# A change to a kernel

A Trainium2 kernel in raw Bass. Each change is traced through the code before it is run; then its result is given, and at the end why.

## The inputs

From the reference program:

~~~python
kernel_name = 'mk_adaln_ffn_d1_seqx_r2_032373'
_drawn_inputs = setup_inputs
def setup_inputs(seed: int=0):
    np.random.seed(seed)
    _w = jnp.asarray
    def _rec_inputs():
        import jax
        import jax.numpy as jnp
        _rk = jax.random.key(seed)
        x = -0.000125 + 0.9999 * jax.random.normal(jax.random.fold_in(_rk, 1), (2, 2048, 512), jnp.float32)
        _lenS = 2048 - jax.random.randint(jax.random.fold_in(_rk, 7), (2,), 0, max(1, 2048 // 4) + 1, jnp.int32)
        _lenS2 = 2048 - jax.random.randint(jax.random.fold_in(_rk, 8), (2,), 0, max(1, 2048 // 4) + 1, jnp.int32)
        cond_1024 = jax.random.uniform(jax.random.fold_in(_rk, 11), (2, 512), jnp.float32, 0.0, 0.999927)
        return (x, cond_1024)
    x, cond_1024 = _rec_inputs()
    def _L0_cond_setup():
        import jax, jax.numpy as jnp
        import numpy as np
        DT = 0.001
        key = jax.random.key(seed)
        k1, k2 = jax.random.split(key)
        inputs = jax.random.normal(k1, (16, 1024, 512), dtype=jnp.float32)
        initial_state = jax.random.uniform(k2, (16, 512), dtype=jnp.float32)
        return {'inputs': inputs, 'initial_state': initial_state}
    _L0_cond_all = _L0_cond_setup()
    _L0_cond_in = {k: v for k, v in _L0_cond_all.items() if k in ()}
    del _L0_cond_all
    def _L0_ffn_setup():
        import jax, jax.numpy as jnp
        import numpy as np
        B, S, D = (4, 1024, 512)
        N_EXPERTS, EXPERT_SIZE = (16, 128)
        WIDTH = N_EXPERTS * EXPERT_SIZE
        key = jax.random.key(seed)
        k_x, k_w1, k_w2, k_g = jax.random.split(key, 4)
        x = jax.random.normal(k_x, (B, S, D), dtype=jnp.float32)
        w1 = jax.random.normal(k_w1, (D, WIDTH), dtype=jnp.float32) / np.sqrt(D).astype(np.float32)
        b1 = jnp.zeros((WIDTH,), dtype=jnp.float32)
        w2 = jax.random.normal(k_w2, (WIDTH, D), dtype=jnp.float32) / np.sqrt(WIDTH).astype(np.float32)
        b2 = jnp.zeros((D,), dtype=jnp.float32)
        return {'x': x, 'w1': w1, 'b1': b1, 'w2': w2, 'b2': b2}
    _L0_ffn_all = _L0_ffn_setup()
    _L0_ffn_in = {k: v for k, v in _L0_ffn_all.items() if k in ('w1', 'b1', 'w2', 'b2')}
    del _L0_ffn_all
    return {'x': x, 'cond_1024': cond_1024, 'L0_ffn_w1': _L0_ffn_in['w1'], 'L0_ffn_b1': _L0_ffn_in['b1'], 'L0_ffn_w2': _L0_ffn_in['w2'], 'L0_ffn_b2': _L0_ffn_in['b2']}
def setup_inputs(seed=0):
    import zlib
    import numpy as np
    out = dict(_drawn_inputs(seed))
    spreads = {'L0_ffn_b1': (0.0, 0.8), 'L0_ffn_b2': (0.0, 0.8)}
    factors = {}
    for name, (base, spread) in spreads.items():
        noise = np.random.default_rng([zlib.crc32(name.encode()), seed]).standard_normal(out[name].shape)
        drawn = base * np.exp(spread * noise) if base else spread * noise
        out[name] = jnp.asarray(drawn.astype(out[name].dtype))
    for name, factor in factors.items():
        out[name] = (out[name] * factor).astype(out[name].dtype)
    return out
~~~

## The kernel

This version passes the check below. Parts that the changes do not touch are left out, as marked.

~~~python
from contextlib import ExitStack
import numpy as np
import concourse.bass as bass
from concourse import mybir
ALU = mybir.AluOpType
ACT = mybir.ActivationFunctionType
AXIS = mybir.AxisListType
F32 = mybir.dt.float32
BF16 = mybir.dt.bfloat16
I32 = mybir.dt.int32
P = 128
DT = 0.001
PER_DT = float(np.float32(1.0 / float(np.float32(DT))))
def spike_ffn(nc, x, x_turned, cond, cond_cols, w1, w1_turned, w2_rows, b1_cols, b2, out):
    B, S, D = x.shape
    F = w1.shape[1]
    BLK = S // P
    DC = D // P
    FC = F // P
    NE = B * DC
    ROWS = B * S
    XQ = 4
    TQ = BLK // XQ
    XH = 8
    TH = BLK // XH
    WQ = 4
    W1_GROUPS = ((0, 1), (1, 3), (3, 5), (5, 7), (7, 9), (9, 11), (11, 13), (13, 16))
    W2_GROUPS = ((0, 1), (1, 3), (3, 6), (6, 9), (9, 12), (12, 14), (14, 16))
    WARM = 8
    BY_HAND = 11
    FAR = 4.0 * ROWS
    NEVER = 1.0e30
    assert BLK == 16 and D == 512 and B == 2 and F == 2048
    x_blk = x.rearrange("b (p t) d -> b p t d", t=BLK)
    out_blk = out.rearrange("b (p t) d -> b p t d", t=BLK)
    out_rows = out.rearrange("b s d -> (b s) d")
    x_rows = x.rearrange("b s d -> (b s) d")
    x_sixteen = x_turned.rearrange("b d (k t) -> (b d k) t", t=BLK)
    def piece(q):
        return slice(q * TQ, (q + 1) * TQ)
    with ExitStack() as ctx:
        def sb(name, shape, dt=F32):
            return ctx.enter_context(nc.sbuf_tensor(name, shape, dt))
        def sem(name):
            return ctx.enter_context(nc.semaphore(name))
        def psum(name, banks=1):
            return ctx.enter_context(nc.psum_tensor(name, [P, banks * 512], F32))
        x_sb = [sb(f"x_sb{b}", [P, BLK, D]) for b in range(B)]
        table_hidden = sb("table_hidden", [P, FC, D])
        w2_sb = sb("w2_sb", [P, FC, D])
        w1_sb = sb("w1_sb", [P, DC, F])
        total_two = sb("total_two", [P, TH, D])
        total = [sb(f"total{b}", [P, D]) for b in range(B)]
        block_sum = sb("block_sum", [P, B, DC, P + 1])
        under = [sb(f"under{b}", [P, DC, P]) for b in range(B)]
        idle_part = sb("idle_part", [P, D])
        idle_row = sb("idle_row", [P, D])
        b2_row = sb("b2_row", [P, D])
        block_hot = [sb(f"block_hot{b}", [P, DC, P], BF16) for b in range(B)]
        block_hot_t = [sb(f"block_hot_t{b}", [P, DC, P], BF16) for b in range(B)]
        token_under = sb("token_under", [P, NE, BLK + 1], BF16)
        token_hot = sb("token_hot", [P, NE, BLK], BF16)
        many = [sb(f"many{b}", [P, BLK]) for b in range(B)]
        many_run = [sb(f"many_run{b}", [P, BLK], BF16) for b in range(B)]
        grid = [sb(f"grid{b}", [P, 2 * BLK], BF16) for b in range(B)]
        member_run = [sb(f"member_run{b}", [P, DC], BF16) for b in range(B)]
        place_hot = [sb(f"place_hot{b}", [P, DC, P], BF16) for b in range(B)]
        facts_high = sb("facts_high", [P, NE, 3], BF16)
        facts_low = sb("facts_low", [P, NE, 3], BF16)
        w1_at = [sb(f"w1_at{b}", [P, 1], I32) for b in range(B)]
        place_fact = [sb(f"place_fact{b}", [P, 2]) for b in range(B)]
        place_slot = [sb(f"place_slot{b}", [P, P]) for b in range(B)]
        spk_t = sb("spk_t", [P, DC, P])
        ident = sb("ident", [P, P])
        ident_b = sb("ident_b", [P, P], BF16)
        ones_b = sb("ones_b", [P, P], BF16)
        upper_b = sb("upper_b", [P, P], BF16)
        up_to = sb("up_to", [P, P])
        ones = sb("ones", [P, P])
        token_keep = sb("token_keep", [P, DC * BLK], BF16)
        b1_col = sb("b1_col", [P, FC])
        relu_b1 = sb("relu_b1", [P, FC])
        minus_relu_b1 = sb("minus_relu_b1", [P, FC])
        start_c = sb("start_c", [P, NE])
        goal = sb("goal", [P, 2, NE])
        half_ulp = sb("half_ulp", [P, 2, NE])
        start_t = sb("start_t", [P, 2, NE])
        below = sb("below", [P, 2, NE])
        theta_p = sb("theta_p", [P, 2, NE])
        theta_q = sb("theta_q", [P, 2, NE])
        theta_c = sb("theta_c", [P, 2, NE])
        theta = sb("theta", [P, 2, NE])
        theta_sum = sb("theta_sum", [P, 2, NE])
        part_i = sb("part_i", [P, 1], I32)
        name_i = sb("name_i", [P, P + 1], I32)
        name_f = sb("name_f", [P, P + 1])
        block_name = name_f[:, 0:P]
        slot_name = name_f[:, 1:P + 1]
        sixteen_i = sb("sixteen_i", [P, NE], I32)
        sixteen_f = sb("sixteen_f", [P, NE])
        blocks_under = sb("blocks_under", [P, NE])
        sum_at = sb("sum_at", [P, NE])
        sixteen_at = sb("sixteen_at", [P, NE], I32)
        rates = sb("rates", [P, NE, BLK])
        climb = sb("climb", [P, NE, BLK])
        slot_part = sb("slot_part", [P, DC, BLK])
        count_part = sb("count_part", [P, NE, BLK])
        met = sb("met", [P, NE])
        is_member = sb("is_member", [P, NE])
        place = sb("place", [P, NE])
        row_at = sb("row_at", [P, NE])
        not_single = sb("not_single", [P, NE])
        to_single = sb("to_single", [P, NE], I32)
        none_far = sb("none_far", [P, 1])
        from_general = sb("from_general", [P, 1], I32)
        general_x = sb("general_x", [P, D])
# ... lines 117 to 182 left out
        first_columns_ready = sem("first_columns_ready")
        table_hidden_ready = sem("table_hidden_ready")
        table_summed = sem("table_summed")
        table_rows_ready = sem("table_rows_ready")
        totals_ready = sem("totals_ready")
        totals_summed = sem("totals_summed")
        blocks_compared = sem("blocks_compared")
        sums_ready = sem("sums_ready")
        idle_part_cleared = sem("idle_part_cleared")
        b2_first_in = sem("b2_first_in")
        idle_part_ready = sem("idle_part_ready")
        idle_term_ready = sem("idle_term_ready")
        idle_hand_ready = sem("idle_hand_ready")
        sixteen_listed = sem("sixteen_listed")
        sixteen_got = [sem(f"sixteen_got{b}") for b in range(B)]
        token_ready = sem("token_ready")
        blocks_picked = sem("blocks_picked")
        blocks_turned = sem("blocks_turned")
        blocks_copied = sem("blocks_copied")
        tokens_counted = sem("tokens_counted")
        general_run = sem("general_run")
        general_before = sem("general_before")
        general_numbered = sem("general_numbered")
        given_back = sem("given_back")
        members_counted = sem("members_counted")
        members_before = sem("members_before")
        places_ready = sem("places_ready")
        places_summed = sem("places_summed")
        places_listed = sem("places_listed")
        slots_placed = sem("slots_placed")
        rows_summed = sem("rows_summed")
        singles_listed = sem("singles_listed")
        general_listed = sem("general_listed")
        general_got = sem("general_got")
        odd_ready = sem("odd_ready")
        checks_summed = sem("checks_summed")
        redo_ready = sem("redo_ready")
        idle_summed = sem("idle_summed")
        idle_copied = sem("idle_copied")
        idle_added = [[sem(f"idle_added{b}_{q}") for q in range(XQ)] for b in range(B)]
        idle_stored = [sem(f"idle_stored{b}") for b in range(B)]
        hidden_summed = sem("hidden_summed")
        hidden_ready = sem("hidden_ready")
        out_summed = sem("out_summed")
        row_ready = sem("row_ready")
        singles_scattered = sem("singles_scattered")
        general_scattered = sem("general_scattered")
        again_init_in = sem("again_init_in")
        again_turned = sem("again_turned")
        again_at_ready = sem("again_at_ready")
        again_got = sem("again_got")
        again_spk_ready = sem("again_spk_ready")
        again_spk_turned = sem("again_spk_turned")
        again_spk_copied = sem("again_spk_copied")
        again_hidden_summed = sem("again_hidden_summed")
        again_hidden_ready = sem("again_hidden_ready")
        again_out_summed = sem("again_out_summed")
        again_row_ready = sem("again_row_ready")
        again_scattered = sem("again_scattered")
        passed = sem("passed")
        loop_step = sem("loop_step")
        def over(ap, n):
            return ap.rearrange("p (t o) -> p t o", o=1).to_broadcast([P, ap.shape[1], n])
        def along(ap, m):
            return ap.rearrange("p (o k) -> p o k", o=1).to_broadcast([P, m, ap.shape[1]])
        def own(b):
            return slice(b * DC, (b + 1) * DC)
        w1_group = [g for g, (begin, end) in enumerate(W1_GROUPS) for _ in range(begin, end)]
        w2_group = [g for g, (begin, end) in enumerate(W2_GROUPS) for _ in range(begin, end)]
        def redo_count(eng):
            return eng.value_load(redo_i[0:1, 0:1], min_val=1, max_val=BLK + 1)
        block = ctx.enter_context(nc.Block())
        @block.sync
        def _(sp):
            def load_w1_turned(g):
                begin, end = W1_GROUPS[g]
                sp.dma_start(table_hidden[:, begin:end, :], w1_turned[:, begin:end, :]).then_inc(w1_turned_in[g], 16)
            def load_w2(g):
                begin, end = W2_GROUPS[g]
                sp.dma_start(w2_sb[:, begin:end, :], w2_rows[:, begin:end, :]).then_inc(w2_in[g], 16)
            def load_x(h):
                b, half = h // XH, h % XH
                tokens = slice(half * TH, (half + 1) * TH)
                sp.dma_start(x_sb[b][:, tokens, :], x_blk[b, :, tokens, :]).then_inc(x_in[b][half], 16)
            def store_idle(b, q):
                sp.wait_ge(idle_added[b][q], 1)
                sp.dma_start(out_blk[b, :, piece(q), :], x_sb[b][:, piece(q), :]).then_inc(idle_stored[b], 16)
            load_w1_turned(0)
            load_w2(0)
            load_w1_turned(1)
            load_w2(1)
            sp.dma_start(start_c[:, :], cond_cols).then_inc(start_in, 16)
            load_w2(2)
            load_w1_turned(2)
            for g in range(3, 7):
                load_w2(g)
            for g, begin, end in ((3, 0, 2), (4, 2, 7), (5, 7, 12)):
                for h in range(begin, end):
                    load_x(h)
                load_w1_turned(g)
            for h in range(12, 16):
                load_x(h)
            load_w1_turned(6)
            load_w1_turned(7)
            sp.dma_start(b2_row[:, :], b2.rearrange("(o d) -> o d", o=1).to_broadcast([P, D])).then_inc(b2_in, 16)
            for b in range(B):
                for q in range(XQ):
                    store_idle(b, q)
            for b in range(B):
                sp.wait_ge(idle_stored[b], 16 * XQ)
            sp.wait_ge(singles_scattered, 16 * NE)
            sp.wait_ge(general_scattered, 16)
        @block.gpsimd
        def _(pool):
            steps = [0]
            def chain(ins):
                steps[0] += 1
                ins.then_inc(pool_step, 1)
                pool.wait_ge(pool_step, steps[0])
            chain(pool.memset(ones[:, :], 1.0))
            pool.sem_inc(ones_ready, 1)
            chain(pool.memset(ident[:, :], 0.0))
            chain(pool.memset(ident_b[:, :], 0.0))
            chain(pool.memset(ones_b[:, :], 1.0))
            pool.iota(part_i[:, :], pattern=[[1, 1]], base=0, channel_multiplier=1).then_inc(const_ready, 1)
            pool.iota(name_i[:, :], pattern=[[1, P + 1]], base=0, channel_multiplier=0).then_inc(const_ready, 1)
            pool.iota(sixteen_i[:, :], pattern=[[P * P, NE]], base=0, channel_multiplier=P).then_inc(const_ready, 1)
            pool.affine_select(out=up_to[:, :], in_=ones[:, :], compare_op=ALU.is_ge, fill=0.0, base=0,
                               pattern=[[1, P]], channel_multiplier=-1).then_inc(const_ready, 1)
            pool.wait_ge(first_columns_ready, 1)
            pool.affine_select(out=ident[:, :], in_=ident[:, :], compare_op=ALU.not_equal, fill=1.0, base=0,
                               pattern=[[-1, P]], channel_multiplier=1).then_inc(const_ready, 1)
            pool.affine_select(out=ident_b[:, :], in_=ident_b[:, :], compare_op=ALU.not_equal, fill=1.0, base=0,
                               pattern=[[-1, P]], channel_multiplier=1).then_inc(const_ready, 1)
            pool.affine_select(out=upper_b[:, :], in_=ones_b[:, :], compare_op=ALU.is_gt, fill=0.0, base=0,
                               pattern=[[1, P]], channel_multiplier=-1).then_inc(const_ready, 1)
            def rise_levels():
                pool.wait_ge(goals_ready, 1)
                pool.wait_ge(start_in, 16)
                chain(pool.tensor_copy(start_t[:, :, :], along(start_c[:, :], 2)))
                chain(pool.tensor_tensor(below[:, :, :], start_t[:, :, :], goal[:, :, :], ALU.subtract))
                chain(pool.tensor_tensor(below[:, :, :], below[:, :, :], half_ulp[:, :, :], ALU.add))
                chain(pool.tensor_scalar(theta_p[:, :, :], below[:, :, :], -(1.0 - 2.0 ** -24), None, ALU.mult))
                chain(pool.tensor_scalar(theta_q[:, :, :], below[:, :, :], -1.0, None, ALU.mult))
                chain(pool.tensor_scalar(theta[:, :, :], theta_q[:, :, :], 2.0 ** -24 * (1 + 2.0 ** -10), None, ALU.mult))
                chain(pool.tensor_tensor(theta[:, :, :], theta[:, :, :], theta_q[:, :, :], ALU.add))
                for guess in (theta_q, theta_p):
                    chain(pool.tensor_tensor(theta_c[:, :, :], guess[:, :, :], start_t[:, :, :], ALU.add))
                    chain(pool.tensor_tensor(theta_c[:, :, :], theta_c[:, :, :], goal[:, :, :], ALU.subtract))
                    chain(pool.tensor_scalar(theta_c[:, :, :], theta_c[:, :, :], 0.0, None, ALU.is_ge))
                    chain(pool.tensor_tensor(guess[:, :, :], guess[:, :, :], theta_c[:, :, :], ALU.mult))
                    chain(pool.tensor_scalar(theta_c[:, :, :], theta_c[:, :, :], -1.0, 1.0, ALU.mult, ALU.add))
                    chain(pool.tensor_tensor(theta[:, :, :], theta[:, :, :], theta_c[:, :, :], ALU.mult))
                    chain(pool.tensor_tensor(theta[:, :, :], theta[:, :, :], guess[:, :, :], ALU.add))
                chain(pool.tensor_scalar(theta_sum[:, :, :], theta[:, :, :], PER_DT, None, ALU.mult))
                chain(pool.tensor_scalar(theta_c[:, 0, :], theta[:, 0, :], 0.0, NEVER, ALU.is_le, ALU.mult))
                chain(pool.tensor_tensor(theta_sum[:, 0, :], theta_sum[:, 0, :], theta_c[:, 0, :], ALU.add))
            def names():
                pool.wait_ge(const_ready, 3)
                chain(pool.tensor_copy(name_f[:, :], name_i[:, :]))
                chain(pool.tensor_copy(facts_low[:, :, 0:1].rearrange("p e o -> p (e o)"), part_i[:, :].to_broadcast([P, NE])))
                chain(pool.tensor_copy(sixteen_f[:, :], sixteen_i[:, :]))
            rise_levels()
            names()
            pool.sem_inc(levels_ready, 1)
            for k in range(1, FC - BY_HAND):
                pool.wait_ge(idle_term_ready, k + 1)
                chain(pool.tensor_tensor(idle_term[0], idle_term[0], idle_term[k], ALU.add))
            pool.wait_ge(idle_hand_ready, 1)
            pool.tensor_tensor(idle_part[:, :], idle_part[:, :], idle_term[0], ALU.add).then_inc(idle_part_ready, 1)
            last_row = pool.to_reg(ROWS - 1)
            def get_sixteens(b):
                pool.wait_ge(sixteen_listed, b + 1)
                for c in range(DC):
                    col = b * DC + c
                    pool.indirect_dma_start(out=rates[:, col, :], out_offset=None, in_=x_sixteen,
                                            in_offset=bass.IndirectOffsetOnAxis(ap=sixteen_at[:, col:col + 1], axis=0)
                                            ).then_inc(sixteen_got[b], 16)
            def get_w1(b):
                pool.wait_ge(places_listed, b + 1)
                pool.indirect_dma_start(out=w1_got_rows[b], out_offset=None, in_=w1,
                                        in_offset=bass.IndirectOffsetOnAxis(ap=w1_at[b][:, :], axis=0)
                                        ).then_inc(w1_got[b], 16)
            def add_row(to, row):
                pool.indirect_dma_start(out=out_rows, out_offset=bass.IndirectOffsetOnAxis(ap=to, axis=0),
                                        in_=row, in_offset=None, bounds_check=last_row, oob_is_err=False,
                                        compute_op=ALU.add).then_inc(singles_scattered, 16)
            def add_idle(b, begin, end):
                for t in range(begin, end):
                    pool.wait_ge(x_summed[b], t // TH + 1)
                    last = pool.tensor_tensor(x_sb[b][:, t, :], x_sb[b][:, t, :], idle_row[:, :], ALU.add)
                    if t % TQ == TQ - 1:
                        last.then_inc(idle_added[b][t // TQ], 1)
            pool.wait_ge(idle_copied, 1)
            add_idle(0, 0, 6)
            get_sixteens(0)
            add_idle(0, 6, 12)
            get_sixteens(1)
            get_w1(0)
            get_w1(1)
            pool.wait_ge(general_listed, 1)
            pool.indirect_dma_start(out=general_x[:, :], out_offset=None, in_=x_rows,
                                    in_offset=bass.IndirectOffsetOnAxis(ap=from_general[:, :], axis=0)
                                    ).then_inc(general_got, 16)
            add_idle(1, 12, 16)
            pool.wait_ge(singles_listed, 1)
            for b in range(B):
                pool.wait_ge(idle_stored[b], 16 * XQ)
                for c in range(DC):
                    col = b * DC + c
                    pool.wait_ge(table_rows_ready, c + 1)
                    add_row(to_single[:, col:col + 1], table_row[c])
            pool.wait_ge(redo_ready, 1)
            redo = redo_count(pool)
            pool.wait_ge(row_ready, 1)
            pool.indirect_dma_start(out=out_rows, out_offset=bass.IndirectOffsetOnAxis(ap=to_general[:, :], axis=0),
                                    in_=new_row, in_offset=None, bounds_check=last_row, oob_is_err=False
                                    ).then_inc(general_scattered, 16)
            with pool.If(redo > 1):
                pool.wait_ge(singles_scattered, 16 * NE)
                pool.wait_ge(general_scattered, 16)
                pool.dma_start(w1_sb[:, :, :], w1.rearrange("(c p) f -> p c f", p=P)).then_inc(w1_in, 16)
                pool.dma_start(own_init, cond.rearrange("(o b) d -> o b d", o=1).to_broadcast([P, B, D])).then_inc(
                    again_init_in, 16)
                for b in range(B):
                    with pool.Fori(1, redo) as tile:
                        pool.wait_ge(again_at_ready, tile + b * BLK)
                        pool.sem_inc(passed, 1)
                        pool.indirect_dma_start(out=own_x, out_offset=None, in_=x_rows,
                                                in_offset=bass.IndirectOffsetOnAxis(ap=own_at_i[:, :], axis=0)
                                                ).then_inc(again_got, 16)
                        pool.wait_ge(again_row_ready, tile + b * BLK)
                        pool.sem_inc(passed, 1)
                        pool.indirect_dma_start(out=out_rows,
                                                out_offset=bass.IndirectOffsetOnAxis(ap=own_at_i[:, :], axis=0),
                                                in_=own_row, in_offset=None, bounds_check=last_row,
                                                oob_is_err=False).then_inc(again_scattered, 16)
                        pool.wait_ge(again_scattered, tile * 16 + b * BLK * 16)
                        pool.sem_inc(passed, 1)
                    pool.sem_inc(passed, 1)
                pool.sem_inc(passed, 1)
        @block.scalar
        def _(act):
            steps = [0]
            def chain(ins):
                steps[0] += 1
                ins.then_inc(act_step, 1)
                act.wait_ge(act_step, steps[0])
            act.dma_start(b1_col[:, :], b1_cols).then_inc(b1_in, 16)
            def table_chunk(m, part):
                act.wait_ge(w1_turned_in[w1_group[m]], 16)
                weights = table_hidden[:, m, part]
                chain(act.activation(weights, weights, ACT.Relu, bias=b1_col[:, m:m + 1], scale=PER_DT))
                act.activation(weights, weights, ACT.Identity, bias=minus_relu_b1[:, m:m + 1]).then_inc(table_hidden_ready, 1)
            def idle_product(k):
                m = BY_HAND + k
                act.wait_ge(w2_in[w2_group[m]], 16)
                act.activation(idle_term[k], w2_sb[:, m, :], ACT.Copy, scale=relu_b1[:, m:m + 1]).then_inc(idle_term_ready, 1)
            def copy_blocks(b):
                act.wait_ge(blocks_turned, b + 1)
                act.activation(block_hot_t[b][:, :, :], ps_small[:, :].rearrange("p (c k) -> p c k", c=DC),
                               ACT.Copy).then_inc(blocks_copied, 1)
            def copy_sums(b):
                act.wait_ge(blocks_compared, b + 1)
                act.activation(block_sum[:, b, :, 1:P + 1], ps_turn[:, :].rearrange("p (c k) -> p c k", c=DC),
                               ACT.Copy).then_inc(sums_ready, 1)
            act.wait_ge(idle_part_cleared, 1)
            act.dma_start(idle_part[0:1, :], b2.rearrange("(o d) -> o d", o=1)).then_inc(b2_first_in, 16)
            act.wait_ge(b1_in, 16)
            act.activation(relu_b1[:, :], b1_col[:, :], ACT.Relu).then_inc(relu_b1_ready, 1)
            act.wait_ge(b1_ready, 1)
            for c in range(1, DC):
                table_chunk(0, slice(c * P, (c + 1) * P))
            for half in range(2):
                table_chunk(1, slice(half * 2 * P, (half + 1) * 2 * P))
            for m in range(2, FC):
                table_chunk(m, slice(0, D))
                if 2 <= m <= 4:
                    for k in range(max(0, 2 * m - 5), 2 * m - 3):
                        idle_product(k)
                if m == 6:
                    act.wait_ge(idle_summed, 1)
# ... lines 465 to 473 left out
            def relu_hidden(m, summed, count, ready):
                act.wait_ge(summed, count)
                act.activation(hidden[m], ps_hidden[m % 2][:, 0:P], ACT.Relu,
                               bias=b1_col[:, m:m + 1], scale=PER_DT).then_inc(ready, 1)
# ... lines 478 to 498 left out
        def _(dve):
            steps = [0]
            def chain(ins):
                steps[0] += 1
                ins.then_inc(dve_step, 1)
                dve.wait_ge(dve_step, steps[0])
# ... lines 505 to 519 left out
            def first_columns():
                dve.wait_ge(b1_in, 16)
                dve.tensor_scalar(minus_relu_b1[:, :], b1_col[:, :], -1.0, 0.0, ALU.mult, ALU.min).then_inc(b1_ready, 1)
                dve.wait_ge(w1_turned_in[0], 16)
                weights = table_hidden[:, 0, 0:P]
                chain(dve.tensor_scalar(weights, weights, PER_DT, b1_col[:, 0:1], ALU.mult, ALU.add))
                dve.wait_ge(b1_ready, 1)
                dve.tensor_scalar(weights, weights, 0.0, minus_relu_b1[:, 0:1], ALU.max, ALU.add).then_inc(
                    first_columns_ready, 1)
            def idle_by_hand(m):
                if m == 0:
                    dve.wait_ge(relu_b1_ready, 1)
                    dve.wait_ge(b2_first_in, 16)
                dve.wait_ge(w2_in[w2_group[m]], 16)
                step = dve.scalar_tensor_tensor(out=ps_idle[:, :] if m < BY_HAND - 1 else idle_part[:, :],
                                                in0=w2_sb[:, m, :], scalar=relu_b1[:, m:m + 1],
                                                in1=ps_idle[:, :] if m > 0 else idle_part[:, :], op0=ALU.mult, op1=ALU.add)
                if m < BY_HAND - 1:
                    chain(step)
                else:
                    step.then_inc(idle_hand_ready, 1)
            def block_totals(b, begin, end):
# ... lines 542 to 544 left out
                for h in range(begin, end):
                    dve.wait_ge(x_in[b][h], 16)
                    tokens = x_sb[b][:, h * TH:(h + 1) * TH, :]
                    if h == 0:
                        step = dve.tensor_scalar(sums, tokens, 0.0, None, ALU.max)
                    else:
                        step = dve.scalar_tensor_tensor(out=sums if h < XH - 1 else total_two[:, :, :], in0=tokens, scalar=0.0,
                                                        in1=sums, op0=ALU.max, op1=ALU.add)
                    step.then_inc(x_summed[b], 1)
# ... lines 554 to 557 left out
            def find_blocks(b):
                mine = own(b)
                dve.wait_ge(levels_ready, 1)
                dve.wait_ge(totals_summed, b + 1)
                chain(dve.tensor_tensor(under[b][:, :, :], ps_turn[:, :].rearrange("p (c k) -> p c k", c=DC),
                                        over(theta_sum[:, 0, mine], P), ALU.is_lt))
                dve.sem_inc(blocks_compared, 1)
                chain(dve.tensor_reduce(blocks_under[:, mine], under[b][:, :, :], AXIS.X, ALU.add))
                dve.scalar_tensor_tensor(out=sixteen_at[:, mine], in0=blocks_under[:, mine], scalar=float(P - 1),
                                         in1=sixteen_f[:, mine], op0=ALU.min, op1=ALU.add).then_inc(sixteen_listed, 1)
            def find_sums(b):
                mine = own(b)
                dve.wait_ge(sums_ready, b + 1)
                chain(dve.scalar_tensor_tensor(out=under[b][:, :, :], in0=under[b][:, :, :], scalar=DT,
                                               in1=block_sum[:, b, :, 1:P + 1], op0=ALU.mult, op1=ALU.mult))
                chain(dve.tensor_reduce(sum_at[:, mine], under[b][:, :, :], AXIS.X, ALU.max))
            def pick_blocks(b):
                dve.tensor_tensor(block_hot[b][:, :, :], over(blocks_under[:, own(b)], P), along(block_name, DC),
                                  ALU.is_equal).then_inc(blocks_picked, 1)
                chain(dve.tensor_scalar(facts_high[:, own(b), 2:3].rearrange("p e o -> p (e o)"), blocks_under[:, own(b)],
                                        float(BLK), float(b * S), ALU.mult, ALU.add))
# ... lines 579 to 591 left out
            def find_general(b):
                dve.wait_ge(tokens_counted, b + 1)
                chain(dve.tensor_scalar(many[b][:, :], ps_counts[b], 1.5, None, ALU.is_gt))
                chain(dve.tensor_tensor_scan(many_run[b][:, :], ones[:, 0:BLK], many[b][:, :], 0.0, ALU.mult, ALU.add))
                chain(dve.tensor_copy(grid[b][:, BLK:2 * BLK], ps_counts[b]))
                dve.sem_inc(general_run, 1)
            def number_general(b):
                dve.wait_ge(general_before, b + 1)
                chain(dve.scalar_tensor_tensor(out=grid[b][:, 0:BLK], in0=many_run[b][:, :], scalar=ps_before[b],
                                               in1=many[b][:, :], op0=ALU.add, op1=ALU.mult))
                dve.sem_inc(general_numbered, 1)
            def find_slots(b):
                mine = own(b)
                dve.wait_ge(given_back, b + 1)
                chain(dve.tensor_tensor(slot_part[:, :, :], ps_back[:, mine, 0:BLK], token_hot[:, mine, :], ALU.mult))
                with nc.allow_low_precision(reason="whole numbers that the type holds"):
                    chain(dve.tensor_reduce(facts_high[:, mine, 1:2].rearrange("p e o -> p (e o)"), slot_part[:, :, :],
                                            AXIS.X, ALU.add))
            def count_members(b):
                mine = own(b)
                chain(dve.tensor_scalar(is_member[:, mine], facts_high[:, mine, 1:2].rearrange("p e o -> p (e o)"), 0.5, None,
                                        ALU.is_gt))
                chain(dve.tensor_tensor_scan(member_run[b][:, :], ones[:, 0:DC], is_member[:, mine], 0.0, ALU.mult, ALU.add))
                dve.sem_inc(members_counted, 1)
                with nc.allow_low_precision(reason="whole numbers that the type holds"):
                    chain(dve.tensor_reduce(facts_low[:, mine, 2:3].rearrange("p e o -> p (e o)"),
                                            token_under[:, mine, 1:BLK], AXIS.X, ALU.add))
            def place_members(b):
                mine = own(b)
                dve.wait_ge(members_before, b + 1)
                chain(dve.scalar_tensor_tensor(out=place[:, mine], in0=member_run[b][:, :], scalar=ps_members[b],
                                               in1=is_member[:, mine], op0=ALU.add, op1=ALU.mult))
                chain(dve.tensor_tensor(place_hot[b][:, :, :], over(place[:, mine], P), along(slot_name, DC), ALU.is_equal))
                dve.sem_inc(places_ready, 1)
            def list_places(b):
                dve.wait_ge(places_summed, b + 1)
                dve.tensor_copy(w1_at[b][:, :], ps_places[b][:, 0:1]).then_inc(places_listed, 1)
                dve.tensor_copy(place_fact[b][:, 1:2], ps_places[b][:, 2:3])
                dve.tensor_scalar(place_slot[b][:, :], slot_name, ps_places[b][:, 1:2], None, ALU.is_equal).then_inc(
                    slots_placed, 1)
            def list_singles():
                chain(dve.tensor_tensor(count_part[:, :, :], ps_back[:, :, BLK:2 * BLK], token_hot[:, :, :], ALU.mult))
                chain(dve.tensor_reduce(met[:, :], count_part[:, :, :], AXIS.X, ALU.add))
                chain(dve.tensor_tensor(row_at[:, :], facts_high[:, :, 2:3].rearrange("p e o -> p (e o)"),
                                        facts_low[:, :, 2:3].rearrange("p e o -> p (e o)"), ALU.add))
                chain(dve.tensor_scalar(not_single[:, :], met[:, :], 1.0, FAR, ALU.not_equal, ALU.mult))
                dve.tensor_tensor(to_single[:, :], row_at[:, :], not_single[:, :], ALU.add).then_inc(singles_listed, 1)
            def find_odd():
                dve.tensor_tensor(over_two[:, :].rearrange("p (b c) -> p b c", b=B), block_sum[:, :, :, P],
                                  theta_sum[:, 1, :].rearrange("p (b c) -> p b c", b=B), ALU.is_ge)
                chain(dve.tensor_scalar(under_zero[:, :], start_c[:, :], 0.0, float(2 * P), ALU.is_lt, ALU.mult))
                chain(dve.scalar_tensor_tensor(out=over_two[:, :], in0=over_two[:, :], scalar=float(2 * P), in1=under_zero[:, :],
                                               op0=ALU.mult, op1=ALU.add))
                chain(dve.tensor_reduce(checks[:, 3:4], over_two[:, :], AXIS.X, ALU.add))
            def count_crowd():
                chain(dve.tensor_tensor(checks[:, 0:1], many_run[0][:, BLK - 1:BLK], many_run[1][:, BLK - 1:BLK], ALU.add))
                for b in range(B):
                    chain(dve.tensor_copy(checks[:, b + 1:b + 2], member_run[b][:, DC - 1:DC]))
                dve.sem_inc(odd_ready, 1)
            def list_general():
                dve.wait_ge(rows_summed, 1)
                chain(dve.tensor_scalar(slot_count[:, :], ps_rows[:, 0:1], 1.0, None, ALU.max))
                chain(dve.reciprocal(slot_count[:, :], slot_count[:, :]))
                chain(dve.tensor_scalar(slot_row[:, :], ps_rows[:, 1:2], slot_count[:, 0:1], None, ALU.mult))
                chain(dve.tensor_scalar(none_far[:, :], ps_rows[:, 0:1], 0.5, FAR, ALU.is_lt, ALU.mult))
                dve.tensor_copy(from_general[:, :], slot_row[:, :])
                dve.tensor_tensor(to_general[:, :], slot_row[:, :], none_far[:, :], ALU.add).then_inc(general_listed, 1)
            def judge():
                dve.wait_ge(checks_summed, 1)
                chain(dve.tensor_scalar(crowd[:, :], ps_checks[:, 0:4], P + 0.5, float(BLK), ALU.is_gt, ALU.mult))
                chain(dve.tensor_reduce(redo_f[:, :], crowd[:, :], AXIS.X, ALU.max))
                dve.tensor_scalar(redo_i[:, :], redo_f[:, :], 1.0, None, ALU.add).then_inc(redo_ready, 1)
            def add_idle(b, begin, end):
                dve.wait_ge(idle_copied, 1)
                tokens = x_sb[b][:, begin:end, :]
                last = dve.tensor_tensor(tokens, tokens, along(ps_idle[:, :], end - begin), ALU.add)
                if end % TQ == 0:
                    last.then_inc(idle_added[b][end // TQ - 1], 1)
            first_columns()
            for m in range(BY_HAND):
                idle_by_hand(m)
            block_totals(0, 0, XH)
            block_totals(1, 0, 2)
            find_blocks(0)
            block_totals(1, 2, 6)
            find_sums(0)
            block_totals(1, 6, XH)
            pick_blocks(0)
            find_blocks(1)
            find_tokens(0)
            pick_blocks(1)
            find_general(0)
            find_sums(1)
            number_general(0)
            find_slots(0)
            count_members(0)
            place_members(0)
            find_tokens(1)
            list_places(0)
            find_general(1)
            number_general(1)
            find_odd()
            find_slots(1)
            count_members(1)
            place_members(1)
            list_places(1)
            add_idle(0, 12, 16)
            list_singles()
            count_crowd()
            list_general()
            add_idle(1, 0, 4)
            add_idle(1, 4, 8)
            add_idle(1, 8, 12)
            judge()
            dve.wait_ge(general_got, 16)
            dve.wait_ge(b2_in, 16)
            chain(dve.tensor_tensor(general_x[:, :], general_x[:, :], b2_row[:, :], ALU.add))
            dve.wait_ge(out_summed, 1)
            dve.tensor_tensor(new_row, ps_out[:, :], general_x[:, :], ALU.add).then_inc(row_ready, 1)
            def loop_chain(ins):
                ins.then_inc(loop_step, 1)
                dve.wait_ge(loop_step, 1)
                dve.sem_clear(loop_step)
            def round_down(to, sums):
                loop_chain(dve.tensor_copy(own_near, sums))
                loop_chain(dve.tensor_tensor(to, own_near, sums, ALU.is_gt))
                loop_chain(dve.tensor_tensor(to, own_near, to, ALU.subtract))
            def again_spikes(b, tile):
                dve.sem_inc(again_at_ready, 1)
                dve.wait_ge(again_got, tile * 16 + b * BLK * 16)
                loop_chain(dve.tensor_scalar(own_rate, own_x, 0.0, DT, ALU.max, ALU.mult))
                loop_chain(dve.tensor_tensor(own_run, own_run, own_rate, ALU.add))
                loop_chain(dve.tensor_tensor(own_rate, own_run, own_before, ALU.add))
                loop_chain(dve.tensor_tensor(own_rate, own_rate, own_init[:, b, :], ALU.add))
                round_down(own_floor, own_rate)
                loop_chain(dve.tensor_tensor(own_floor, own_floor, end_floor, ALU.min))
                loop_chain(dve.tensor_tensor(own_rate, end_floor, own_floor, ALU.subtract))
                loop_chain(dve.scalar_tensor_tensor(out=own_floor, in0=own_rate, scalar=is_last[:, 0:1], in1=own_floor,
                                                    op0=ALU.mult, op1=ALU.add))
                loop_chain(dve.tensor_tensor(own_spk, own_floor, old_floor, ALU.subtract))
                dve.sem_inc(again_spk_ready, 1)
                loop_chain(dve.tensor_copy(old_floor, own_floor))
                loop_chain(dve.tensor_scalar(own_token[:, :], own_token[:, :], 1.0, None, ALU.add))
                loop_chain(dve.tensor_scalar(is_last[:, :], own_token[:, :], BLK - 1.0, None, ALU.is_equal))
                dve.wait_ge(again_out_summed, tile + b * BLK)
                loop_chain(dve.tensor_tensor(own_row, ps_out[:, :], b2_row[:, :], ALU.add))
                loop_chain(dve.tensor_tensor(own_row, own_row, own_x, ALU.add))
                dve.sem_inc(again_row_ready, 1)
                dve.wait_ge(again_scattered, tile * 16 + b * BLK * 16)
                loop_chain(dve.tensor_scalar(own_at[:, :], own_at[:, :], 1.0, None, ALU.add))
                loop_chain(dve.tensor_copy(own_at_i[:, :], own_at[:, :]))
            dve.wait_ge(redo_ready, 1)
            redo = redo_count(dve)
            for b in range(B):
                dve.wait_ge(idle_stored[b], 16 * XQ)
            with dve.If(redo > 1):
                dve.wait_ge(again_init_in, 16)
                for b in range(B):
                    dve.wait_ge(again_turned, b + 1)
                    loop_chain(dve.tensor_scalar(own_before, ps_turn[:, :], DT, None, ALU.mult))
                    loop_chain(dve.tensor_scalar(own_after, ps_met[:, :], DT, None, ALU.mult))
                    loop_chain(dve.tensor_tensor(own_rate, own_before, own_init[:, b, :], ALU.add))
                    round_down(old_floor, own_rate)
                    loop_chain(dve.tensor_tensor(own_rate, own_after, own_init[:, b, :], ALU.add))
                    round_down(end_floor, own_rate)
                    loop_chain(dve.memset(own_run, 0.0))
                    loop_chain(dve.memset(own_token[:, :], 0.0))
                    loop_chain(dve.memset(is_last[:, :], 0.0))
                    loop_chain(dve.tensor_scalar(own_at[:, :], part_i[:, :], float(BLK), float(b * S), ALU.mult, ALU.add))
                    loop_chain(dve.tensor_copy(own_at_i[:, :], own_at[:, :]))
                    with dve.Fori(1, redo) as tile:
                        again_spikes(b, tile)
                    dve.sem_inc(passed, 1)
                dve.sem_inc(passed, 1)
            dve.sem_inc(passed, 1)
        @block.tensor
        def _(pe):
            def parts_ready(m, end):
                if m == 0:
                    return end - 1
                return DC - 1 + (end + 1) // 2 if m == 1 else DC + m
            def table_part(m, begin, end):
                if m == 0 and end == 1:
                    pe.wait_ge(first_columns_ready, 1)
                else:
                    pe.wait_ge(table_hidden_ready, parts_ready(m, end))
                pe.wait_ge(w2_in[w2_group[m]], 16)
                for c in range(begin, end):
                    last = pe.matmul(ps_table[c][:, :], table_hidden[:, m, c * P:(c + 1) * P], w2_sb[:, m, :],
                                     start=(m == 0), stop=(m == FC - 1))
                if end == DC:
                    last.then_inc(table_summed, 1)
            def table_chunk(m):
                table_part(m, 0, DC)
            def sum_idle():
                pe.wait_ge(idle_part_ready, 1)
                pe.matmul(ps_idle[:, :], ones[:, :], idle_part[:, :], start=True, stop=True).then_inc(idle_summed, 1)
            def sum_totals(b):
                pe.wait_ge(totals_ready, b + 1)
                if b > 0:
                    pe.wait_ge(sums_ready, b)
                else:
                    pe.wait_ge(const_ready, 4)
                for c in range(DC):
                    last = pe.matmul(ps_turn[:, c * P:(c + 1) * P], total[b][:, c * P:(c + 1) * P], up_to[:, :],
                                     start=True, stop=True)
                last.then_inc(totals_summed, 1)
            def turn_blocks(b):
                pe.wait_ge(blocks_picked, b + 1)
                if b == 0:
                    pe.wait_ge(const_ready, 6)
                else:
                    pe.wait_ge(blocks_copied, b)
                for c in range(DC):
                    last = pe.matmul(ps_small[:, c * P:(c + 1) * P], block_hot[b][:, c, :], ident_b[:, :], start=True, stop=True)
                last.then_inc(blocks_turned, 1)
            def count_tokens(b):
                pe.wait_ge(token_ready, b + 1)
                for c in range(DC):
                    last = pe.matmul(ps_counts[b], block_hot[b][:, c, :], token_hot[:, b * DC + c, :],
                                     start=(c == 0), stop=(c == DC - 1))
                last.then_inc(tokens_counted, 1)
            def count_before(b):
                pe.wait_ge(general_run, b + 1)
                pe.wait_ge(const_ready, 7)
                last = pe.matmul(ps_before[b], upper_b[:, :], many_run[b][:, BLK - 1:BLK], start=True, stop=(b == 0))
                if b > 0:
                    last = pe.matmul(ps_before[b], ones_b[:, :], many_run[0][:, BLK - 1:BLK], start=False, stop=True)
                last.then_inc(general_before, 1)
            def give_back(b):
                pe.wait_ge(general_numbered, b + 1)
                pe.wait_ge(blocks_copied, b + 1)
                for c in range(DC):
                    last = pe.matmul(ps_back[:, b * DC + c, :], block_hot_t[b][:, c, :], grid[b][:, :], start=True, stop=True)
                last.then_inc(given_back, 1)
            def count_members(b):
                pe.wait_ge(members_counted, b + 1)
                pe.wait_ge(sums_ready, B)
                pe.matmul(ps_members[b], upper_b[:, :], member_run[b][:, DC - 1:DC], start=True, stop=True).then_inc(
                    members_before, 1)
            def sum_places(b):
                pe.wait_ge(places_ready, b + 1)
                for facts in (facts_high, facts_low):
                    for c in range(DC):
                        last = pe.matmul(ps_places[b], place_hot[b][:, c, :], facts[:, b * DC + c, :],
                                         start=(facts is facts_high and c == 0), stop=(facts is facts_low and c == DC - 1))
                last.then_inc(places_summed, 1)
            def sum_rows():
                pe.wait_ge(slots_placed, B)
                for b in range(B):
                    last = pe.matmul(ps_rows, place_slot[b][:, :], place_fact[b][:, :], start=(b == 0), stop=(b == B - 1))
                last.then_inc(rows_summed, 1)
            def general_first(m):
                if m >= 2:
                    pe.wait_ge(hidden_ready, m - 1)
                for b in range(B):
                    last = pe.matmul(ps_hidden[m % 2][:, 0:P], w1_got_rows[b][:, m * P:(m + 1) * P], place_slot[b][:, :],
                                     start=(b == 0), stop=(b == B - 1))
                last.then_inc(hidden_summed, 1)
            def general_second(m):
                if m == 0:
                    pe.wait_ge(table_rows_ready, 1)
                pe.wait_ge(hidden_ready, m + 1)
                last = pe.matmul(ps_out[:, :], hidden[m], w2_sb[:, m, :], start=(m == 0), stop=(m == FC - 1))
                if m == FC - 1:
                    last.then_inc(out_summed, 1)
            def sum_checks():
                pe.wait_ge(odd_ready, 1)
                pe.wait_ge(table_rows_ready, DC)
                pe.matmul(ps_checks[:, 0:4], ones[:, :], checks[:, :], start=True, stop=True).then_inc(checks_summed, 1)
            def first_layer(ready, base):
                for m in range(FC):
                    if m >= 2:
                        pe.wait_ge(ready, base + m - 1)
                    for c in range(DC):
                        last = pe.matmul(ps_hidden[m % 2][:, 0:P], w1_sb[:, c, m * P:(m + 1) * P],
                                         spk_t[:, c, :], start=(c == 0), stop=(c == DC - 1))
                    yield last
            def second_layer(ready, base):
                for m in range(FC):
                    pe.wait_ge(ready, base + m + 1)
                    last = pe.matmul(ps_out[:, :], hidden[m], w2_sb[:, m, :], start=(m == 0), stop=(m == FC - 1))
                return last
# ... lines 875 to 959 left out
def kernel(**inputs):
# ... lines 961 to 965 left out
    B, S, D = x.shape
# ... lines 967 to 978 left out
    for name, value in layouts.items():
        a = np.ascontiguousarray(value)
        arrays[f"in_{name}"] = a
        args.append(nc.dram_tensor(f"in_{name}", a.shape, mybir.dt.from_np(a.dtype), kind="ExternalInput").ap())
    out = nc.dram_tensor("out", (B, S, D), mybir.dt.float32, kind="ExternalOutput").ap()
# ... lines 984 to 987 left out
~~~

## The check

Each version is built for the chip and then run in the instruction-level simulator with its race detector on. The run must end, and the outputs must be finite and agree with the reference within bounds. A version can fail by a data race, a semaphore race, a deadlock, NaN or inf, wrong values, a read of memory that it has not written, or a refusal by the build. The simulator fills memory that was never written with NaN and refuses most reads of bytes that still belong to an earlier tile.

## Change 1, to the kernel above

~~~diff
--- before.py
+++ after.py
@@ -28,6 +28,7 @@
     W2_GROUPS = ((0, 1), (1, 3), (3, 6), (6, 9), (9, 12), (12, 14), (14, 16))
     WARM = 8
     BY_HAND = 11
+    EARLY = 10
     FAR = 4.0 * ROWS
     NEVER = 1.0e30
     assert BLK == 16 and D == 512 and B == 2 and F == 2048
@@ -265,7 +266,7 @@
                 tokens = slice(half * TH, (half + 1) * TH)
                 sp.dma_start(x_sb[b][:, tokens, :], x_blk[b, :, tokens, :]).then_inc(x_in[b][half], 16)
             def store_idle(b, q):
-                sp.wait_ge(idle_added[b][q], 1)
+                sp.wait_ge(idle_added[b][q], 2 if b == 0 and q == EARLY // TQ else 1)
                 sp.dma_start(out_blk[b, :, piece(q), :], x_sb[b][:, piece(q), :]).then_inc(idle_stored[b], 16)
             load_w1_turned(0)
             load_w2(0)
@@ -371,12 +372,12 @@
                 for t in range(begin, end):
                     pool.wait_ge(x_summed[b], t // TH + 1)
                     last = pool.tensor_tensor(x_sb[b][:, t, :], x_sb[b][:, t, :], idle_row[:, :], ALU.add)
-                    if t % TQ == TQ - 1:
+                    if t % TQ == TQ - 1 or (b == 0 and t == EARLY - 1):
                         last.then_inc(idle_added[b][t // TQ], 1)
             pool.wait_ge(idle_copied, 1)
             add_idle(0, 0, 6)
             get_sixteens(0)
-            add_idle(0, 6, 12)
+            add_idle(0, 6, EARLY)
             get_sixteens(1)
             get_w1(0)
             get_w1(1)
@@ -695,10 +696,11 @@
             count_members(1)
             place_members(1)
             list_places(1)
-            add_idle(0, 12, 16)
             list_singles()
             count_crowd()
             list_general()
+            add_idle(0, EARLY, 12)
+            add_idle(0, 12, 16)
             add_idle(1, 0, 4)
             add_idle(1, 4, 8)
             add_idle(1, 8, 12)
~~~

### Trace

1. Hunks in order.
 - `EARLY = 10` is a new Python constant.
 - `store_idle`: the wait on `idle_added[0][2]` rises from 1 to 2 (10 // 4 = 2); the others stay 1.
 - Pool `add_idle`: an extra increment at b = 0, t = 9, on `idle_added[0][2]`.
 - Pool range (0, 6, 12) becomes (0, 6, 10), touching `x_sb[0]` tokens 10 and 11, and `get_sixteens(1)` comes sooner.
 - Vector: `add_idle(0, 12, 16)` moves behind `list_general()`, with `add_idle(0, 10, 12)` before it. Both read `ps_idle` and write `x_sb[0]`.

2. Coverage of `x_sb[0]`. Pool handles t = 0..5, then 6..9. Vector handles 10..11, then 12..15. All sixteen tokens get the idle term exactly once. For b = 1, Vector does 0..11 and Pool 12..15, as before. No token is doubled or missed.

3. Increments by hand. Pool at t = 3 raises [0][0], at t = 7 raises [0][1], at t = 9 raises [0][2] (9 // 4 = 2). The call (1, 12, 16) raises only [1][3] at t = 15, since the new clause needs b == 0. Vector `add_idle(0, 10, 12)`: 12 % 4 == 0, so [12 // 4 - 1] = [2] rises; (0, 12, 16) raises [3]. Totals: [0][2] reaches 2, every other reaches 1.

4. Can the wait for 2 be met by one side only? Exactly two increments exist, one from each engine, and both are required. Pool's rides on t = 9 and Vector's on its own add. Neither is reused or cleared. The Trainium skill's PSUM page says an increment attached to an engine instruction fires on completion.

5. Does Pool's t = 9 increment also cover t = 8? Both adds work on the same partitions, and the GPSIMD page gives each core its own 16 partitions, taking the next instruction after finishing its share. An instruction completes only when all eight cores have drained. Each core has therefore finished t = 8 before t = 9, and the increment covers both.

6. Do Pool and Vector meet in memory? Pool writes tokens 8 and 9, Vector 10 and 11, in separate 512-element rows of `x_sb[0]`. The store of `piece(2)` reads 8..11 after both increments. Pool's adds at 8 and 9 wait for `x_summed[0]` at 5, raised by the Vector reads of those tokens.

7. What did the moved call carry? It held `dve.wait_ge(idle_copied, 1)`, which `list_singles`, `count_crowd` and `list_general` now precede. Their inputs: `ps_back`, finished under `given_back` 2 in `find_slots(1)`; `token_hot`, `facts_high` and `facts_low`, chained; `many_run` and `member_run`, chained; `ps_rows`, under `rows_summed`. None is `ps_idle` or `idle_row`. Both moved adds still perform the wait themselves before reading `ps_idle`.

8. Is there a new same-engine hazard at the junctions? `list_places(1)` ends with unchained writes to `w1_at`, `place_fact`, `place_slot`; `list_singles` reads none of them. `list_general` ends with `from_general` and `to_general`; the idle adds read neither. `list_singles` ends in `to_single`, which `count_crowd` does not read. Shape: `along(ps_idle[:, :], 2)` is [P, 2, 512], matching `tokens`, with one PSUM input, legal on Vector.

9. PSUM banks. `list_singles` now reads `ps_back` right after `slots_placed`, close to `sum_rows` writing `ps_rows`. Do they share a bank? The allocation lies in lines 117 to 182, left out. In the earlier order nothing made `list_singles` wait for `rows_summed` either: the interposed add delayed it without ordering it. The change removes distance, not an edge, so a check by ordering sees the same pair; a check by simulated time could differ if the bank is shared. This remains a residual risk. The reads of `ps_idle` now join those of `add_idle(1, ...)`, which already overlapped the same general-path matmuls.

10. Deadlock. Sync now blocks on [0][2] until Vector passes `list_general`, which needs `rows_summed`, hence `slots_placed`. All loads, `b2_row` included, are issued before the first store. Pool needs `general_listed` before it waits on `idle_stored`, and Vector raises it before the adds. Vector's `idle_stored` waits come after `new_row`. No printed engine waits for an idle store ahead of `sum_rows`; PE's calling order is left out, but its printed helpers hold no `idle_stored` wait.

11. Pool's earlier `get_sixteens(1)`, `get_w1(0)` and `get_w1(1)` keep their waits on `sixteen_listed` and `places_listed`. Those are raised by Vector without help from Pool's removed two adds.

12. Weighing. Counts, coverage and waits agree. The riskiest new access is the store of `piece(2)` fed by two engines, closed by the wait for 2 in `store_idle`. The unseen bank layout of step 9 is the remaining doubt. The forecast is a pass.

Verdict before the run: it passes the check (chance of passing: 91 in 100).

### Result

The version passed the check. It also gave the right result on a Trainium2 chip.

## Why change 1 passed

A near version failed with a data race:

~~~text
RaceCondition: Single-core race (core 0)
READ(x_sb0) without proper synchronization with prior op WRITE(x_sb0) which is Pool instruction #61, but this READ is only synchronized with Pool instructions through #60. The current op is SDMA packets on HWDGE queue of SP (qSPDynamicHW) engines 0,1,2,3,4,5,6,7,8,9,10,11,12,13,14,15 (#35 on engine 0).
Prior Instruction I-233 :  PL TensorTensor wait:S[x_summed0]>=5 out=[dt.float32@x_sb0_set+4096:[[8192, 128], [1, 512]]] in=[dt.float32@x_sb0_set+4096:[[8192, 128], [1, 512]], dt.float32@idle_row_set:[[512, 128], [1, 512]]] op=AluOpType.add 
[cut]
~~~

From that version to this one:

~~~diff
--- before.py
+++ after.py
@@ -29,4 +29,5 @@
     WARM = 8
     BY_HAND = 11
+    EARLY = 10
     FAR = 4.0 * ROWS
     NEVER = 1.0e30
@@ -266,5 +267,5 @@
                 sp.dma_start(x_sb[b][:, tokens, :], x_blk[b, :, tokens, :]).then_inc(x_in[b][half], 16)
             def store_idle(b, q):
-                sp.wait_ge(idle_added[b][q], 1)
+                sp.wait_ge(idle_added[b][q], 2 if b == 0 and q == EARLY // TQ else 1)
                 sp.dma_start(out_blk[b, :, piece(q), :], x_sb[b][:, piece(q), :]).then_inc(idle_stored[b], 16)
             load_w1_turned(0)
@@ -372,10 +373,10 @@
                     pool.wait_ge(x_summed[b], t // TH + 1)
                     last = pool.tensor_tensor(x_sb[b][:, t, :], x_sb[b][:, t, :], idle_row[:, :], ALU.add)
-                    if t % TQ == TQ - 1:
+                    if t % TQ == TQ - 1 or (b == 0 and t == EARLY - 1):
                         last.then_inc(idle_added[b][t // TQ], 1)
             pool.wait_ge(idle_copied, 1)
             add_idle(0, 0, 6)
             get_sixteens(0)
-            add_idle(0, 6, 10)
+            add_idle(0, 6, EARLY)
             get_sixteens(1)
             get_w1(0)
@@ -699,5 +700,5 @@
             count_crowd()
             list_general()
-            add_idle(0, 10, 12)
+            add_idle(0, EARLY, 12)
             add_idle(0, 12, 16)
             add_idle(1, 0, 4)
~~~

The store of `piece(2)` of `x_sb[0]` covers tokens 8 to 11, and two engines now finish it: Pool adds tokens 8 and 9, Vector adds 10 and 11. The easiest break is a store that hears from only one of them.

In the near version `store_idle` waited for 1. Pool raised a semaphore only at `t % TQ == TQ - 1`, so t = 9 raised nothing, and Vector's increment under `end % TQ == 0` met the wait alone. The message fits. Pool #61 writes at offset 4096 = 8 × 512, token 8, with `S[x_summed0]>=5` = 8 // 2 + 1. The SP read was ordered only through #60. #60 is likely token 7, whose increment on `idle_added[0][1]` the previous store awaits.

Here `or (b == 0 and t == EARLY - 1)` adds Pool's increment on `idle_added[0][2]`, and `2 if b == 0 and q == EARLY // TQ else 1` requires both. The two increments are the only ones on that semaphore, so neither engine can meet the wait alone. The deciding rule, that a DMA read must be ordered after the writes of every engine that wrote its bytes, comes from the message and the code. The skill's PSUM page adds that an increment attached to an engine instruction fires on completion. This version passed in the simulator and on a chip; the near version on a chip is not run.

The trace in hindsight. The forecast was right. Steps 3 and 4 decided it: the recount gives two increments on `idle_added[0][2]`, one per engine, and one on each other `idle_added` semaphore. Step 5 rightly asked whether the increment at t = 9 also covers t = 8, the write named in the near version's message. 

Step 9 rested on the left-out PSUM allocation, and step 10 partly on the left-out calling order of the tensor engine. The pass settles both for the simulator's schedule. The chip run gave the right result, but by itself it does not prove that no bank could ever collide on another timing.

To carry over. When a piece that one engine finished is split between two, and one DMA then reads it, check that each engine's last write raises the semaphore and that the DMA's wait equals the sum, so that neither increment alone can meet it.
